# A change to a kernel

A Trainium2 kernel in Tile. Each change is traced through the code before it is run; then its result is given, and at the end why.

## The kernel

This version passes the check below. Lines that stand in the diff are not repeated here, as marked.

~~~python
from contextlib import ExitStack
import numpy as np
import concourse.bacc as bacc
import concourse.bass as bass
import concourse.tile as tile
from concourse import mybir
from concourse._compat import with_exitstack
from concourse.bass_utils import run_bass_kernel_spmd
from concourse.masks import make_identity
F32 = mybir.dt.float32
AF = mybir.ActivationFunctionType
ALU = mybir.AluOpType
PSUM = bass.MemoryType.PSUM
DRAM = bass.MemoryType.DRAM
HW = 56
L = HW * HW
C = 192
CP = 96
NT = 7
T = L // NT
RT = T // HW
D1 = 576
DC = 72
NCH = D1 // DC
LAGS = 2 * HW - 1
RPE = 32
LAMBDA = 0.95
DI = 384
# ... lines 29 to 48 stand in the diff
    nc = tc.nc
    B = out.shape[0]
    const = ctx.enter_context(tc.tile_pool(name="const", bufs=1))
    small = ctx.enter_context(tc.tile_pool(name="small", bufs=2))
    dram = ctx.enter_context(tc.tile_pool(name="dram", bufs=1, space=DRAM))
    def load(name, pool=const):
        t = pool.tile(list(a[name].shape), F32, name=name, tag=name)
        nc.sync.dma_start(t, a[name])
        return t
    ident = const.tile([128, 128], F32, name="ident")
    make_identity(nc, ident)
    gmat = load("gmat")
    eps = const.tile([128, 1], F32, name="eps")
    nc.vector.memset(eps, 1e-5)
    gstat = const.tile([CP, B, 2, 2], F32, name="gstat")
    x1d = [dram.tile([CP, 2, L], F32, name=f"x1d{b}") for b in range(B)]
    def group_stats(src, mean, rstd, ps_pool, tag):
        st = small.tile([CP, 2, NT, 6], F32, name="gst")
        mv = small.tile([CP, 2, 2], F32, name="gmv")
        for c in range(2):
            for t in range(NT):
                nc.vector.bn_stats(st[:, c, t, :], src[:, c, t * T : (t + 1) * T])
            nc.vector.bn_aggr(mv[:, c, :], st[:, c])
        pm = ps_pool.tile([CP, 2], F32, name="pm", tag=tag)
        nc.tensor.matmul(pm, gmat, mv[:, :, 0], start=True, stop=True)
        nc.vector.tensor_copy(mean, pm)
        dv = small.tile([CP, 2], F32, name="gdv")
        nc.vector.tensor_sub(dv, mv[:, :, 0], mean)
        nc.vector.tensor_mul(dv, dv, dv)
        nc.vector.tensor_add(dv, dv, mv[:, :, 1])
        pv = ps_pool.tile([CP, 2], F32, name="pv", tag=tag)
        nc.tensor.matmul(pv, gmat, dv, start=True, stop=True)
        sd = small.tile([CP, 2], F32, name="gsd")
        nc.scalar.activation(sd, pv, AF.Sqrt, bias=eps[:CP])
        nc.vector.reciprocal(rstd, sd)
    with ExitStack() as l0:
        w0 = l0.enter_context(tc.tile_pool(name="w0", bufs=1))
        big = l0.enter_context(tc.tile_pool(name="big", bufs=1))
        two = l0.enter_context(tc.tile_pool(name="two", bufs=2))
        ps = l0.enter_context(tc.tile_pool(name="ps", bufs=2, space=PSUM))
        po_pool = l0.enter_context(tc.tile_pool(name="po", bufs=1, space=PSUM))
        wq, wv, wp, wo = (load(n, w0) for n in ("q_wT", "v_wT", "p_wT", "o_wT"))
        qb, vb, pb = (load(n, w0) for n in ("q_b", "v_b", "p_b"))
        ob = load("o_b", w0)
        ad = dram.tile([2, D1, LAGS], F32, name="ad")
        td = dram.tile([2, HW, D1, HW], F32, name="td")
        with tc.tile_pool(name="rpe", bufs=1) as rp:
            lags = load("lags", rp)
            sl = load("slope", rp)
            nc.vector.tensor_scalar(sl, sl, 0.0, 1.0, ALU.max, ALU.min)
            nc.vector.tensor_scalar(sl, sl, 1.0 - LAMBDA, LAMBDA, ALU.mult, ALU.add)
            zero = rp.tile([DC, HW - 1], F32, name="zero")
            nc.vector.memset(zero, 0.0)
            decay = rp.tile([DC, NCH, LAGS], F32, name="decay")
            nc.vector.memset(decay[:, :, HW - 1 : HW], 1.0)
            for ch in range(NCH):
                nc.vector.tensor_tensor_scan(
                    decay[:, ch, HW:],
                    sl[:, ch : ch + 1].to_broadcast([DC, HW - 1]),
                    zero,
                    1.0,
                    ALU.mult,
                    ALU.add,
                )
                nc.vector.tensor_copy(decay[:, ch, HW - 2 :: -1], decay[:, ch, HW:])
            for ax, t in enumerate(("t1", "t2")):
                m = {n: load(f"{t}_{n}", rp) for n in ("w0", "b0", "ws", "bs", "wo", "bo")}
                r = rp.tile([RPE, LAGS], F32, name="r0", bufs=2)
                nc.scalar.activation(r, lags, AF.Relu, bias=m["b0"], scale=m["w0"])
                for i in range(3):
                    pr = ps.tile([RPE, LAGS], F32, name="pr", tag="proj")
                    nc.tensor.matmul(pr, m["ws"][:, i, :], r, start=True, stop=True)
                    r = rp.tile([RPE, LAGS], F32, name="r0", bufs=2)
                    nc.scalar.activation(r, pr, AF.Relu, bias=m["bs"][:, i : i + 1])
                am = rp.tile([DC, NCH, LAGS], F32, name="am", bufs=2)
                for ch in range(NCH):
                    pa = ps.tile([DC, LAGS], F32, name="pa", tag="proj")
                    nc.tensor.matmul(
                        pa, m["wo"][:, ch * DC : (ch + 1) * DC], r, start=True, stop=True
                    )
                    nc.vector.scalar_tensor_tensor(
                        am[:, ch, :], pa, m["bo"][:, ch : ch + 1], decay[:, ch, :], ALU.add, ALU.mult
                    )
                nc.sync.dma_start(ad[ax].rearrange("(c p) l -> p c l", p=DC), am)
                for j in range(HW):
                    eng = nc.sync if j % 2 else nc.scalar
                    eng.dma_start(td[ax, j], ad[ax, :, HW - 1 - j : LAGS - j])
        lh = [big.tile([120, DC, HW], F32, name=f"lh{i}") for i in range(2)]
        rh = [big.tile([120, DC, HW], F32, name=f"rh{i}") for i in range(2)]
        for t in lh + rh:
            nc.gpsimd.memset(t[32:64], 0.0)
        for b in range(B):
            acc = big.tile([CP, 2, L], F32, name="acc")
            for c in range(2):
                nc.sync.dma_start(acc[:, c, :], a["x"][b, c])
            mean = small.tile([CP, 2], F32, name="mean0")
            rstd = small.tile([CP, 2], F32, name="rstd0")
            group_stats(acc, mean, rstd, ps, "proj")
            xn = big.tile([CP, 2, L], F32, name="xn")
            for c in range(2):
                nc.vector.tensor_scalar(
                    xn[:, c], acc[:, c], mean[:, c : c + 1], rstd[:, c : c + 1], ALU.subtract, ALU.mult
                )
                nc.vector.tensor_scalar(acc[:, c], acc[:, c], ob[:, c : c + 1], None, ALU.add)
            def project(w, bias, ch, t, name):
                pp = ps.tile([DC, T], F32, name="pp", tag="proj")
                for c in range(2):
                    nc.tensor.matmul(
                        pp,
                        w[:, c, ch * DC : (ch + 1) * DC],
                        xn[:, c, t * T : (t + 1) * T],
                        start=(c == 0),
                        stop=(c == 1),
                    )
                s = two.tile([DC, T], F32, name=name)
                nc.scalar.activation(s, pp, AF.Silu, bias=bias[:, ch : ch + 1])
                return s
            for ch in range(NCH):
                lt, rt = lh[ch % 2], rh[ch % 2]
                nc.sync.dma_start(lt[0:HW], td[0, :, ch * DC : (ch + 1) * DC, :])
                nc.sync.dma_start(rt[64 : 64 + HW], td[1, :, ch * DC : (ch + 1) * DC, :])
                qv = two.tile([DC, L], F32, name="qv")
                for t in range(NT):
                    q = project(wq, qb, ch, t, "q")
                    v = project(wv, vb, ch, t, "v")
                    nc.vector.tensor_mul(qv[:, t * T : (t + 1) * T], q, v)
                for g in range(8):
                    pt = ps.tile([HW, 7, DC], F32, name="pt", tag="turn")
                    for i in range(7):
                        h = g * 7 + i
                        nc.tensor.transpose(
                            pt[:, i, :], qv[:, h * HW : (h + 1) * HW], ident[:DC, :DC]
                        )
                    nc.scalar.copy(
                        rt[0:HW, :, g * 7 : g * 7 + 7], pt.rearrange("p h d -> p d h")
                    )
                for g in range(8):
                    pt = ps.tile([HW, 7, DC], F32, name="pt", tag="turn")
                    for i in range(7):
                        nc.tensor.transpose(pt[:, i, :], qv[:, g * 7 + i :: HW], ident[:DC, :DC])
                    nc.vector.tensor_copy(
                        lt[64 : 64 + HW, :, g * 7 : g * 7 + 7], pt.rearrange("p w d -> p d w")
                    )
                o = big.tile([HW, DC, HW], F32, name="o")
                for g in range(DC // 9):
                    pz = ps.tile([HW, 9, HW], F32, name="pz", tag="toep")
                    for i in range(9):
                        d = g * 9 + i
                        nc.tensor.matmul(pz[:, i, :], lt[:, d, :], rt[:, d, :], start=True, stop=True)
                    if g % 2:
                        nc.vector.tensor_copy(o[:, g * 9 : g * 9 + 9, :], pz)
                    else:
                        nc.scalar.copy(o[:, g * 9 : g * 9 + 9, :], pz)
                for t in range(NT):
                    p = project(wp, pb, ch, t, "p")
                    pt = ps.tile([DC, T], F32, name="pt", tag="turn")
                    for i in range(RT):
                        nc.tensor.transpose(
                            pt[:, i * HW : (i + 1) * HW], o[:, :, t * RT + i], ident[:HW, :HW]
                        )
                    g = two.tile([DC, T], F32, name="g")
                    nc.vector.tensor_mul(g, p, pt)
                    po = po_pool.tile([CP, 2, 512], F32, name="po")
                    for c in range(2):
                        nc.tensor.matmul(
                            po[:, c, :T], wo[:, ch, c * CP : (c + 1) * CP], g, start=True, stop=True
                        )
                    sl_ = slice(t * T, (t + 1) * T)
                    nc.vector.tensor_add(acc[:, :, sl_], acc[:, :, sl_], po[:, :, :T])
# ... lines 218 to 232 stand in the diff
    nc.vector.tensor_scalar(anf, anf, -1.0, None, ALU.mult)
    ds = load("Ds", w1)
    dsum = w1.tile([128, NB], F32, name="dsum")
# ... lines 236 to 445 stand in the diff
    def split(v, p):
        v = np.asarray(v, np.float32)
        return t(np.swapaxes(v.reshape(-1, p, *v.shape[1:]), 0, 1))
    a = {}
    x = np.asarray(i["x"], np.float32)
    a["x"] = t(x.reshape(x.shape[0], L, 2, CP).transpose(0, 2, 3, 1))
    for n in "qvp":
        a[f"{n}_wT"] = split(np.asarray(i[f"L0_conv_{n}_w"]).T, CP)
        a[f"{n}_b"] = split(i[f"L0_conv_{n}_b"], DC)
    a["o_wT"] = split(np.asarray(i["L0_conv_o_w"]).T, DC)
    a["o_b"] = split(i["L0_conv_o_b"], CP)
    a["slope"] = split(np.asarray(i["L0_conv_slope"])[0], DC)
    for n in ("t1", "t2"):
        p = f"L0_conv_{n}_"
        a[f"{n}_w0"] = t(i[p + "w0"])
        a[f"{n}_b0"] = t(np.asarray(i[p + "b0"])[:, None])
        a[f"{n}_ws"] = t(np.asarray(i[p + "ws"]).transpose(2, 0, 1))
        a[f"{n}_bs"] = t(np.asarray(i[p + "bs"]).T)
        a[f"{n}_wo"] = t(np.asarray(i[p + "wo"]).T)
        a[f"{n}_bo"] = split(i[p + "bo"], DC)
    p = "L1_conv_"
    a["W_inT"] = split(np.asarray(i[p + "W_in"]).T, CP)
    a["conv_w"] = split(np.asarray(i[p + "conv_w"]).reshape(DI, 9), 128)
    for n in ("conv_b", "ln_w", "ln_b"):
        a[n] = split(i[p + n], 128)
# ... lines 471 to 479 stand in the diff
    a["Ds"] = t(np.asarray(i[p + "Ds"]).reshape(K, NB, 128).transpose(2, 0, 1))
    a["W_outT"] = split(np.asarray(i[p + "W_out"]).T, 128)
    a["gmat"] = np.kron(np.eye(CP // 6), np.full((6, 6), 1 / 6)).astype(np.float32)
    lag = np.arange(1 - HW, HW, dtype=np.float32)
    a["lags"] = t(np.broadcast_to(np.where(lag < 0, -HW - lag, lag), (RPE, LAGS)))
    return a
def kernel(**inputs):
    arrays = _laid_out(inputs)
    nc = bacc.Bacc("TRN2", target_bir_lowering=False, num_devices=1)
    aps = {
        n: nc.dram_tensor(f"in_{n}", v.shape, F32, kind="ExternalInput").ap() for n, v in arrays.items()
    }
    B = arrays["x"].shape[0]
    out = nc.dram_tensor("out_y", (B, 2, CP, L), F32, kind="ExternalOutput").ap()
    with tile.TileContext(nc) as tc:
        conv_kernel(tc, aps, out)
    r = run_bass_kernel_spmd(nc, [{f"in_{n}": v for n, v in arrays.items()}], core_ids=[0])
    y = np.asarray(r.results[0]["out_y"])
    return np.ascontiguousarray(y.transpose(0, 3, 1, 2)).reshape(B, HW, HW, C)
~~~

## The check

Each version is built for the chip and then run in the instruction-level simulator with its race detector on. The run must end, and the outputs must be finite and agree with the reference within bounds. A version can fail by a data race, a semaphore race, a deadlock, NaN or inf, wrong values, a read of memory that it has not written, or a refusal by the build. The simulator fills memory that was never written with NaN and refuses most reads of bytes that still belong to an earlier tile. Tile gives a tile its slot at its first write; tiles of one tag take their slots in the order in which the code first writes them, while other ready work may be reordered; a deadlock over slots is found when the kernel is built.

## Change 1, to the kernel above

~~~diff
--- before.py
+++ after.py
@@ -29,20 +29,20 @@
 NB = DI // 128
 K = 8
 N = 16
+HN = N // 2
 R = 12
-NC = 8
-LC = L // NC
-RC = LC // HW
 XR = 64
+W = 127
+NG = -(-L // (4 * W))
 DIRS = {
-    0: (False, 1, False),
-    4: (False, 1, True),
-    3: (False, 0, False),
-    7: (False, 0, True),
-    1: (True, 1, False),
-    6: (True, 1, False),
-    5: (True, 1, True),
-    2: (True, 1, True),
+    0: (0, False, 0),
+    4: (0, True, 2),
+    3: (1, False, 0),
+    7: (1, True, 2),
+    1: (2, False, 0),
+    6: (2, False, 1),
+    5: (2, True, 1),
+    2: (2, True, 2),
 }
 @with_exitstack
 def conv_kernel(ctx: ExitStack, tc: tile.TileContext, a: dict, out: bass.AP):
@@ -218,15 +218,9 @@
             group_stats(acc, gstat[:, b, :, 0], gstat[:, b, :, 1], ps, "proj")
             nc.sync.dma_start(x1d[b], acc)
     w1 = ctx.enter_context(tc.tile_pool(name="w1", bufs=1))
-    img = ctx.enter_context(tc.tile_pool(name="img", bufs=1))
-    scr = ctx.enter_context(tc.tile_pool(name="scr", bufs=1))
-    pre = ctx.enter_context(tc.tile_pool(name="pre", bufs=2))
-    wk = ctx.enter_context(tc.tile_pool(name="wk", bufs=3))
-    bcd = ctx.enter_context(tc.tile_pool(name="bcd", bufs=3, space=DRAM))
-    py = ctx.enter_context(tc.tile_pool(name="py", bufs=2, space=PSUM))
-    pm = ctx.enter_context(tc.tile_pool(name="pm", bufs=2, space=PSUM))
-    win, xpw, wout = load("W_inT", w1), load("x_proj", w1), load("W_outT", w1)
-    cw, cb, lnw, lnb = (load(n, w1) for n in ("conv_w", "conv_b", "ln_w", "ln_b"))
+    xpw = load("x_proj", w1)
+    cw, cb, lnw, lnb, pxb = (load(n, w1) for n in ("conv_w", "conv_b", "ln_w", "ln_b", "px_bias"))
+    diag = load("diag", w1)
     an = load("A_logs", w1)
     anf = an.rearrange("p k d n -> p (k d n)")
     nc.scalar.activation(anf, anf, AF.Exp)
@@ -236,210 +230,400 @@
     nc.vector.tensor_reduce(
         dsum, ds.rearrange("p k d -> p d k"), mybir.AxisListType.X, ALU.add
     )
-    ones = w1.tile([128, 128], F32, name="ones")
-    nc.vector.memset(ones, 1.0 / DI)
-    dts = [w1.tile([R + 1, LC], F32, name=f"dts{i}") for i in range(2)]
-    for t in dts:
-        nc.gpsimd.memset(t, 1.0)
-    def lines(t, c0, cols, flip, n_lines, parity):
-        i0 = c0 + (parity - c0) % 2
-        n = (c0 + n_lines - i0 + 1) // 2
-        v = t.rearrange("p d (h w) -> p d h w", w=HW)
-        if cols:
-            v = v.rearrange("p d h w -> p d w h")
-        v = v[:, :, i0 : i0 + 2 * n - 1 : 2, :]
-        return v[:, :, :, ::-1] if flip else v
+    xod = [[dram.tile([128, NB, L], F32, name=f"xo{b}_{o}") for o in range(3)] for b in range(B)]
+    yod = [[dram.tile([128, NB, L], F32, name=f"yo{b}_{o}") for o in range(3)] for b in range(B)]
+    def halves(t):
+        return t.rearrange("p d (h w) -> p d h w", w=HW)
     for b in range(B):
-        def normed(t):
-            x1 = pre.tile([CP, 2, T], F32, name="x1", tag="xs")
+        def normed(pool, t):
+            x1 = pool.tile([CP, 2, T], F32, name="x1")
             nc.sync.dma_start(x1, x1d[b][:, :, t * T : (t + 1) * T])
-            xn = pre.tile([CP, 2, T], F32, name="x1n", tag="du")
+            xn = pool.tile([CP, 2, T], F32, name="x1n")
             for c in range(2):
                 nc.vector.tensor_scalar(
                     xn[:, c], x1[:, c], gstat[:, b, c, 0:1], gstat[:, b, c, 1:2], ALU.subtract, ALU.mult
                 )
             return x1, xn
-        xc = img.tile([128, NB, L], F32, name="xc")
-        for d in range(NB):
-            xp = scr.tile([128, HW + 2, HW + 2], F32, name="xp", tag="scr")
-            for edge in (xp[:, 0, :], xp[:, HW + 1, :], xp[:, :, 0], xp[:, :, HW + 1]):
-                nc.gpsimd.memset(edge, 0.0)
+        with ExitStack() as st:
+            one = st.enter_context(tc.tile_pool(name="prep1", bufs=1))
+            pre = st.enter_context(tc.tile_pool(name="prep", bufs=2))
+            pm = st.enter_context(tc.tile_pool(name="pp", bufs=4, space=PSUM))
+            win = one.tile([CP, 2, 2 * DI], F32, name="win")
+            nc.sync.dma_start(win, a["W_inT"])
+            xp = [one.tile([128, HW + 2, HW + 2], F32, name=f"xp{d}") for d in range(NB)]
+            dg = one.tile([128, NB, 9, 128], F32, name="dg")
+            for d in range(NB):
+                for edge in (xp[d][:, 0, :], xp[d][:, HW + 1, :], xp[d][:, :, 0], xp[d][:, :, HW + 1]):
+                    nc.gpsimd.memset(edge, 0.0)
+                for j in range(9):
+                    nc.vector.tensor_scalar(
+                        dg[:, d, j, :], ident, cw[:, d, j : j + 1], None, ALU.mult
+                    )
             for t in range(NT):
-                _, xn = normed(t)
-                pp = pm.tile([128, T], F32, name="pp", tag="pm")
+                _, xn = normed(pre, t)
+                for d in range(NB):
+                    pp = pm.tile([128, T], F32, name="pp")
+                    for c in range(2):
+                        nc.tensor.matmul(
+                            pp, win[:, c, d * 128 : (d + 1) * 128], xn[:, c], start=(c == 0), stop=(c == 1)
+                        )
+                    nc.scalar.copy(
+                        xp[d][:, 1 + t * RT : 1 + (t + 1) * RT, 1 : HW + 1],
+                        pp.rearrange("p (h w) -> p h w", w=HW),
+                    )
+            xc = one.tile([128, NB, L], F32, name="xc")
+            xcv = xc.rearrange("p d (h w) -> p d h w", w=HW)
+            for t in range(NT):
+                for d in range(NB):
+                    pc = pm.tile([128, RT, HW], F32, name="pc", tag="pp")
+                    for j in range(9):
+                        dy, dx = divmod(j, 3)
+                        nc.tensor.matmul(
+                            pc,
+                            dg[:, d, j, :],
+                            xp[d][:, t * RT + dy : t * RT + dy + RT, dx : dx + HW],
+                            start=(j == 0),
+                            stop=(j == 8),
+                        )
+                    nc.scalar.activation(
+                        xc[:, d, t * T : (t + 1) * T],
+                        pc.rearrange("p h w -> p (h w)"),
+                        AF.Silu,
+                        bias=cb[:, d : d + 1],
+                    )
+                for o in range(2):
+                    xo = pre.tile([128, NB, T], F32, name=f"xo{o}")
+                    for par in range(2):
+                        src = xcv[:, :, t * RT + par : (t + 1) * RT : 2, :]
+                        dst = halves(xo)[:, :, par::2, :]
+                        if par != o:
+                            src = src[:, :, :, ::-1]
+                        if o:
+                            nc.gpsimd.tensor_copy(dst, src)
+                        else:
+                            nc.vector.tensor_copy(dst, src)
+                    nc.sync.dma_start(xod[b][o][:, :, t * T : (t + 1) * T], xo)
+            xct = xcv.rearrange("p d h w -> p d w h")
+            for t in range(NT):
+                xo = pre.tile([128, NB, T], F32, name="xo2", tag="xo0")
+                for par in range(2):
+                    src = xct[:, :, t * RT + par : (t + 1) * RT : 2, :]
+                    dst = halves(xo)[:, :, par::2, :]
+                    if par:
+                        nc.gpsimd.tensor_copy(dst, src[:, :, :, ::-1])
+                    else:
+                        nc.vector.tensor_copy(dst, src)
+                nc.sync.dma_start(xod[b][2][:, :, t * T : (t + 1) * T], xo)
+        with ExitStack() as st:
+            one = st.enter_context(tc.tile_pool(name="scan1", bufs=1))
+            pre = st.enter_context(tc.tile_pool(name="front", bufs=2))
+            one_ = st.enter_context(tc.tile_pool(name="front1", bufs=1))
+            blk = st.enter_context(tc.tile_pool(name="blk", bufs=4))
+            hp = st.enter_context(tc.tile_pool(name="hp", bufs=5))
+            cbp = st.enter_context(tc.tile_pool(name="cbp", bufs=2))
+            cdp = st.enter_context(tc.tile_pool(name="cdp", bufs=3, space=DRAM))
+            pb = st.enter_context(tc.tile_pool(name="pb", bufs=3, space=PSUM))
+            pmisc = st.enter_context(tc.tile_pool(name="pmisc", bufs=1, space=PSUM))
+            pyp = st.enter_context(tc.tile_pool(name="pyp", bufs=1, space=PSUM))
+            ysn = one.tile([128, NB, L], F32, name="ysn")
+            das = [one.tile([128, 2, HN, W + 1], F32, name=f"da{i}") for i in range(3)]
+            for t in das:
+                nc.gpsimd.memset(t[:, :, :, 0], 0.0)
+            yp2 = [pyp.tile([128, 2, 256], F32, name="yps")]
+            n_da = 0
+            def front(k, g):
+                o, rev, _ = DIRS[k]
+                nch = 4 if g < L // (4 * W) else 1
+                u0 = g * 4 * W
+                n = nch * W
+                m = min(n, L - u0)
+                p0 = L - u0 - m if rev else u0
+                f = {"nch": nch, "m": m, "u0": u0, "p0": p0}
+                xs = pre.tile([128, NB, 4 * W], F32, name="xs")
+                lo = n - m if rev else 0
+                if m < n:
+                    z = slice(0, n - m) if rev else slice(m, n)
+                    nc.gpsimd.memset(xs[:, :, z], 0.0)
+                nc.sync.dma_start(xs[:, :, lo : lo + m], xod[b][o][:, :, p0 : p0 + m])
+                f["xs"] = xs
+                def turned(v):
+                    return v[..., ::-1] if rev else v
+                px = pmisc.tile([XR, 512], F32, name="px", tag="misc")
+                for d in range(NB):
+                    nc.tensor.matmul(
+                        px[:, :n], xpw[:, d, k, :], xs[:, d, :n], start=(d == 0), stop=(d == NB - 1)
+                    )
+                pxs = pre.tile([XR, 4 * W], F32, name="pxs")
+                nc.scalar.activation(pxs[:, :n], turned(px[:, :n]), AF.Identity, bias=pxb)
+                yield f
+                dtw = f_dtw[k]
+                delta = pre.tile([128, NB, 4 * W], F32, name="delta")
+                for d in range(NB):
+                    pd = pmisc.tile([128, 512], F32, name="pd", tag="misc")
+                    nc.tensor.matmul(
+                        pd[:, :n], dtw[:, d * 128 : (d + 1) * 128], pxs[0 : R + 1, :n], start=True, stop=True
+                    )
+                    nc.scalar.activation(delta[:, d, :n], pd[:, :n], AF.Softplus)
+                f["delta"] = delta
+                yield f
+                cd = cdp.tile([2, N, 2 * W], F32, name="cd")
+                ns = (nch + 1) // 2
+                w2 = n // ns
+                f["cb"] = []
+                for s in range(ns):
+                    nc.sync.dma_start(cd[s, :, :w2], pxs[48 : 48 + N, s * w2 : (s + 1) * w2])
+                def broadcast(s):
+                    cbt = cbp.tile([128, N, 2 * W], F32, name="cbt")
+                    nc.sync.dma_start(
+                        cbt[:, :, :w2],
+                        cd[s : s + 1, :, :w2].to_broadcast([128, N, w2]),
+                    )
+                    f["cb"].append(cbt)
+                broadcast(0)
+                yield f
+                du = one_.tile([128, NB, 4 * W], F32, name="du")
+                nc.vector.tensor_mul(du[:, :, :n], delta[:, :, :n], turned(xs[:, :, :n]))
+                f["dut"], f["bd"] = [], []
+                for c in range(nch):
+                    pt = pmisc.tile([W, 512], F32, name="pt", tag="misc")
+                    for d in range(NB):
+                        nc.tensor.transpose(
+                            pt[:, d * 128 : (d + 1) * 128], du[:, d, c * W : (c + 1) * W], ident
+                        )
+                    nc.tensor.transpose(
+                        pt[:, DI : DI + XR], pxs[:, c * W : (c + 1) * W], ident[:XR, :XR]
+                    )
+                    dut = blk.tile([W, DI + N], F32, name="dut")
+                    nc.scalar.copy(dut[:, :DI], pt[:, :DI])
+                    nc.scalar.copy(dut[:, DI:], pt[:, DI + 32 : DI + 32 + N])
+                    bd = blk.tile([W, N, 64], F32, name="bd")
+                    nc.vector.tensor_tensor(
+                        bd,
+                        diag[:W].rearrange("p (o j) -> p o j", o=1).to_broadcast([W, N, 64]),
+                        dut[:, DI:].rearrange("p (n o) -> p n o", o=1).to_broadcast([W, N, 64]),
+                        ALU.mult,
+                    )
+                    f["dut"].append(dut)
+                    f["bd"].append(bd)
+                    yield f
+                if ns > 1:
+                    broadcast(1)
+                    yield f
+            def sums(job):
+                k, f, d, s, w, hs, yp = job
+                o, rev, place = DIRS[k]
+                ncs = w // W
+                for half in range(2):
+                    for n in range(HN):
+                        nc.tensor.matmul(
+                            yp[:, :w],
+                            ident,
+                            hs[half][:, :ncs, n, 1:],
+                            start=(half == 0 and n == 0),
+                            stop=(half == 1 and n == HN - 1),
+                        )
+                v0 = s * 2 * W
+                m = min(w, f["m"] - v0)
+                p0 = f["p0"] + (f["m"] - v0 - m if rev else v0)
+                src = yp[:, :m]
+                if rev:
+                    src = src[:, ::-1]
+                dst = ysn[:, d, p0 : p0 + m]
+                if k == 0:
+                    nc.vector.scalar_tensor_tensor(
+                        dst, f["xs"][:, d, v0 : v0 + m], dsum[:, d : d + 1], src, ALU.mult, ALU.add
+                    )
+                elif place == 0:
+                    nc.scalar.copy(dst, src)
+                elif place == 1:
+                    nc.vector.tensor_add(dst, dst, src)
+                else:
+                    if d == 0:
+                        f["yo"] = one.tile([128, NB, 2 * W], F32, name="yo")
+                    yo = f["yo"]
+                    nc.vector.tensor_add(yo[:, d, :m], dst, src)
+                    if d == NB - 1:
+                        nc.sync.dma_start(yod[b][o][:, :, p0 : p0 + m], yo[:, :, :m])
+            f_dtw = {}
+            def get_dtw(k):
+                t = pre.tile([R + 1, DI], F32, name="dtw")
+                nc.sync.dma_start(t, a["dt_w"][:, k, :])
+                f_dtw[k] = t
+            stream = [(k, g) for k in DIRS for g in range(NG)]
+            get_dtw(0)
+            gen = front(*stream[0])
+            for f in gen:
+                pass
+            pending = []
+            n_job = 0
+            for i, (k, g) in enumerate(stream):
+                nxt = None
+                nf = None
+                if i + 1 < len(stream):
+                    if stream[i + 1][1] == 0:
+                        get_dtw(stream[i + 1][0])
+                    nxt = front(*stream[i + 1])
+                if g == 0:
+                    carry = one.tile([128, NB, N], F32, name="carry", bufs=2)
+                    nc.gpsimd.memset(carry, 0.0)
+                nch = f["nch"]
+                ns = (nch + 1) // 2
+                for s in range(ns):
+                    ncs = nch // ns
+                    w = ncs * W
+                    for d in range(NB):
+                        hs, dts = [], []
+                        for half in range(2):
+                            da = das[n_da % 3]
+                            n_da += 1
+                            for n in range(HN):
+                                src = f["delta"][:, d, s * 2 * W : s * 2 * W + w]
+                                nc.scalar.activation(
+                                    da[:, :ncs, n, 1:],
+                                    src.rearrange("p (c t) -> p c t", t=W),
+                                    AF.Exp,
+                                    scale=an[:, k, d, half * HN + n : half * HN + n + 1],
+                                )
+                            dts.append(da)
+                            hs.append(hp.tile([128, 2, HN, W + 1], F32, name="h"))
+                        for c in range(ncs):
+                            dut, bd = f["dut"][2 * s + c], f["bd"][2 * s + c]
+                            for half in range(2):
+                                bx = pb.tile([128, HN, W + 1], F32, name="bx")
+                                prev = (
+                                    hs[half][:, c - 1, :, W]
+                                    if c
+                                    else carry[:, d, half * HN : half * HN + HN]
+                                )
+                                nc.scalar.copy(bx[:, :, 0], prev)
+                                for q in range(2):
+                                    n0 = half * HN + 4 * q
+                                    for r in range(2):
+                                        rows = slice(64 * r, min(64 * r + 64, W))
+                                        nr = rows.stop - rows.start
+                                        nc.tensor.matmul(
+                                            bx[:, 4 * q : 4 * q + 4, 1 + 64 * r : 1 + 64 * r + nr],
+                                            dut[rows, d * 128 : (d + 1) * 128],
+                                            bd[rows, n0 : n0 + 4, :nr],
+                                            start=True,
+                                            stop=True,
+                                        )
+                                nc.vector.tensor_tensor_scan(
+                                    hs[half][:, c].rearrange("p n t -> p (n t)"),
+                                    dts[half][:, c].rearrange("p n t -> p (n t)"),
+                                    bx.rearrange("p n t -> p (n t)"),
+                                    0.0,
+                                    ALU.mult,
+                                    ALU.add,
+                                )
+                        for half in range(2):
+                            h = hs[half]
+                            if g < NG - 1:
+                                nc.scalar.copy(
+                                    carry[:, d, half * HN : half * HN + HN], h[:, ncs - 1, :, W]
+                                )
+                            nc.gpsimd.tensor_tensor(
+                                h[:, :ncs, :, 1:],
+                                h[:, :ncs, :, 1:],
+                                f["cb"][s][:, half * HN : half * HN + HN, :w].rearrange(
+                                    "p n (c t) -> p c n t", t=W
+                                ),
+                                ALU.mult,
+                            )
+                        pending.append((k, f, d, s, w, hs, yp2[0][:, n_job % 2, :]))
+                        n_job += 1
+                        if len(pending) > 1:
+                            sums(pending.pop(0))
+                        if nxt is not None:
+                            nf = next(nxt, nf)
+                if nxt is not None:
+                    for nf in nxt:
+                        pass
+                f = nf
+            while pending:
+                sums(pending.pop(0))
+        with ExitStack() as st:
+            one = st.enter_context(tc.tile_pool(name="ln1", bufs=1))
+            wk = st.enter_context(tc.tile_pool(name="ln", bufs=2))
+            pm = st.enter_context(tc.tile_pool(name="lnp", bufs=2, space=PSUM))
+            py = st.enter_context(tc.tile_pool(name="lny", bufs=1, space=PSUM))
+            win = one.tile([CP, 2, 2 * DI], F32, name="win")
+            nc.sync.dma_start(win, a["W_inT"])
+            wout = one.tile([128, NB, C], F32, name="wout")
+            nc.sync.dma_start(wout, a["W_outT"])
+            ones = one.tile([128, 128], F32, name="ones")
+            nc.vector.memset(ones, 1.0 / DI)
+            yc2 = one.tile([128, NB, L], F32, name="y2")
+            nc.sync.dma_start(yc2, yod[b][2])
+            y2 = yc2.rearrange("p d (w h) -> p d w h", h=HW)
+            for t in range(NT):
+                pos = slice(t * T, (t + 1) * T)
+                x1, xn = normed(wk, t)
+                ya = wk.tile([128, NB, T], F32, name="ya")
+                yb = wk.tile([128, NB, T], F32, name="yb")
+                nc.sync.dma_start(ya, yod[b][0][:, :, pos])
+                nc.sync.dma_start(yb, yod[b][1][:, :, pos])
+                y = wk.tile([128, NB, T], F32, name="y")
+                for par in range(2):
+                    va, vb = (halves(v)[:, :, par::2, :] for v in (ya, yb))
+                    if par:
+                        va = va[:, :, :, ::-1]
+                    else:
+                        vb = vb[:, :, :, ::-1]
+                    nc.vector.tensor_add(halves(y)[:, :, par::2, :], va, vb)
+                for par in range(2):
+                    vy = halves(y)[:, :, :, par::2]
+                    rows = slice(t * RT, (t + 1) * RT)
+                    if par:
+                        hi = HW - 1 - t * RT
+                        v = y2[:, :, 1::2, hi - RT + 1 : hi + 1][:, :, :, ::-1]
+                    else:
+                        v = y2[:, :, 0::2, rows]
+                    nc.vector.tensor_add(vy, vy, v.rearrange("p d w h -> p d h w"))
+                p1 = pm.tile([128, T], F32, name="p1", tag="pm")
+                for d in range(NB):
+                    nc.tensor.matmul(p1, ones, y[:, d], start=(d == 0), stop=(d == NB - 1))
+                yc = wk.tile([128, NB, T], F32, name="yc")
+                for d in range(NB):
+                    nc.vector.tensor_sub(yc[:, d], y[:, d], p1)
+                sq = wk.tile([128, NB, T], F32, name="sq")
+                nc.scalar.activation(sq, yc, AF.Square)
+                p2 = pm.tile([128, T], F32, name="p2", tag="pm")
+                for d in range(NB):
+                    nc.tensor.matmul(p2, ones, sq[:, d], start=(d == 0), stop=(d == NB - 1))
+                rs = wk.tile([128, T], F32, name="rs")
+                nc.scalar.activation(rs, p2, AF.Sqrt, bias=eps)
+                nc.vector.reciprocal(rs, rs)
+                pz = py.tile([128, NB, 512], F32, name="pz")
+                for d in range(NB):
+                    for c in range(2):
+                        nc.tensor.matmul(
+                            pz[:, d, :T],
+                            win[:, c, DI + d * 128 : DI + (d + 1) * 128],
+                            xn[:, c],
+                            start=(c == 0),
+                            stop=(c == 1),
+                        )
+                sz = wk.tile([128, NB, T], F32, name="sz", tag="sq")
+                nc.scalar.activation(sz, pz[:, :, :T], AF.Silu)
+                for d in range(NB):
+                    nc.vector.tensor_mul(yc[:, d], yc[:, d], rs)
+                    nc.vector.tensor_scalar(
+                        yc[:, d], yc[:, d], lnw[:, d : d + 1], lnb[:, d : d + 1], ALU.mult, ALU.add
+                    )
+                nc.vector.tensor_mul(yc, yc, sz)
+                po = py.tile([128, 2, 512], F32, name="po")
                 for c in range(2):
-                    nc.tensor.matmul(
-                        pp, win[:, c, d * 128 : (d + 1) * 128], xn[:, c], start=(c == 0), stop=(c == 1)
-                    )
-                nc.scalar.copy(
-                    xp[:, 1 + t * RT : 1 + (t + 1) * RT, 1 : HW + 1],
-                    pp.rearrange("p (h w) -> p h w", w=HW),
-                )
-            dg = scr.tile([128, 9, 128], F32, name="dg")
-            for j in range(9):
-                nc.vector.tensor_scalar(dg[:, j, :], ident, cw[:, d, j : j + 1], None, ALU.mult)
-            for t in range(NT):
-                pc = pm.tile([128, RT, HW], F32, name="pc", tag="pm")
-                for j in range(9):
-                    dy, dx = divmod(j, 3)
-                    nc.tensor.matmul(
-                        pc,
-                        dg[:, j, :],
-                        xp[:, t * RT + dy : t * RT + dy + RT, dx : dx + HW],
-                        start=(j == 0),
-                        stop=(j == 8),
-                    )
-                nc.scalar.activation(
-                    xc[:, d, t * T : (t + 1) * T],
-                    pc.rearrange("p h w -> p (h w)"),
-                    AF.Silu,
-                    bias=cb[:, d : d + 1],
-                )
-        y = img.tile([128, NB, L], F32, name="y")
-        for d in range(NB):
-            nc.scalar.activation(y[:, d], xc[:, d], AF.Copy, scale=dsum[:, d : d + 1])
-        pending = None
-        def drain():
-            nonlocal pending
-            if pending is None:
-                return
-            yp, k, c0 = pending
-            cols, back, _ = DIRS[k]
-            for parity in range(2):
-                dst = lines(y, c0, cols, parity == back, RC, parity)
-                i0 = (parity - c0) % 2
-                src = yp[:, :, :LC].rearrange("p d (l w) -> p d l w", w=HW)[:, :, i0::2, :]
-                nc.vector.tensor_add(dst, dst, src)
-            pending = None
-        step = 0
-        for k, (cols, back, rev) in DIRS.items():
-            dtw = pre.tile([R + 1, DI], F32, name="dtw")
-            nc.sync.dma_start(dtw, a["dt_w"][:, k, :])
-            carry = pre.tile([128, N, NB], F32, name="carry")
-            order = list(range(NC))
-            if rev:
-                order.reverse()
-            for nth, ci in enumerate(order):
-                c0 = ci * RC
-                xs = pre.tile([128, NB, LC], F32, name="xs")
-                xsl = xs.rearrange("p d (l w) -> p d l w", w=HW)
-                for parity in range(2):
-                    i0 = (parity - c0) % 2
-                    nc.gpsimd.tensor_copy(
-                        xsl[:, :, i0::2, :], lines(xc, c0, cols, parity == back, RC, parity)
-                    )
-                px = pm.tile([XR, LC], F32, name="px", tag="pm")
-                for d in range(NB):
-                    nc.tensor.matmul(
-                        px, xpw[:, d, k, :], xs[:, d], start=(d == 0), stop=(d == NB - 1)
-                    )
-                bcs = pre.tile([2 * N, LC], F32, name="bcs")
-                nc.scalar.copy(bcs, px[32 : 32 + 2 * N])
-                bc_dram = bcd.tile([2 * N, LC], F32, name="bc_dram")
-                nc.sync.dma_start(bc_dram, bcs)
-                dt = dts[step % 2]
-                step += 1
-                nc.scalar.copy(dt[0:R], px[0:R])
-                tmp = scr.tile([128, 3, NB, LC], F32, name="tmp", tag="scr")
-                e, u, ln = tmp[:, 0], tmp[:, 1], tmp[:, 2]
-                delta = pre.tile([128, NB, LC], F32, name="delta")
-                du = pre.tile([128, NB, LC], F32, name="du")
-                for d in range(NB):
-                    pd = pm.tile([128, LC], F32, name="pd", tag="pm")
-                    nc.tensor.matmul(
-                        pd, dtw[:, d * 128 : (d + 1) * 128], dt, start=True, stop=True
-                    )
-                    nc.scalar.activation(e[:, d], pd, AF.Abs)
-                    nc.scalar.activation(delta[:, d], pd, AF.Relu)
-                nc.scalar.activation(e, e, AF.Exp, scale=-1.0)
-                nc.scalar.activation(ln, e, AF.Ln, bias=1.0)
-                nc.scalar.activation(u, e, AF.Copy, bias=1.0)
-                nc.vector.scalar_tensor_tensor(u, u, 1.0, e, ALU.subtract, ALU.subtract)
-                nc.vector.tensor_sub(ln, ln, u)
-                nc.vector.tensor_add(delta, delta, ln)
-                nc.vector.tensor_mul(du, delta, xs)
-                yp = py.tile([128, NB, 512], F32, name="yp")
-                for n in range(N):
-                    if n % 2 == 0:
-                        bc = wk.tile([128, 2, 2, LC], F32, name="bc")
-                        nc.sync.dma_start(
-                            bc.rearrange("p a c l -> p (a c l)"),
-                            bc_dram[2 * n : 2 * n + 4, :]
-                            .rearrange("(o r) l -> o (r l)", o=1)
-                            .to_broadcast([128, 4 * LC]),
-                        )
-                    bn, cn = (
-                        bc[:, n % 2, j : j + 1, :].to_broadcast([128, NB, LC]) for j in range(2)
-                    )
-                    da = wk.tile([128, NB, LC], F32, name="da")
-                    h = wk.tile([128, NB, LC], F32, name="h")
-                    for d in range(NB):
-                        nc.scalar.activation(da[:, d], delta[:, d], AF.Exp, scale=an[:, k, d, n : n + 1])
-                    nc.vector.tensor_tensor(h, du, bn, ALU.mult)
-                    for d in range(NB):
-                        hd, dd = h[:, d], da[:, d]
-                        if rev:
-                            hd, dd = hd[:, ::-1], dd[:, ::-1]
-                        first = carry[:, n, d : d + 1] if nth else 0.0
-                        nc.vector.tensor_tensor_scan(hd, dd, hd, first, ALU.mult, ALU.add)
-                    if nth < NC - 1:
-                        nc.gpsimd.tensor_copy(carry[:, n, :], h[:, :, 0 if rev else LC - 1])
-                    nc.vector.tensor_tensor(h, h, cn, ALU.mult)
                     for d in range(NB):
                         nc.tensor.matmul(
-                            yp[:, d, :LC], ident, h[:, d], start=(n == 0), stop=(n == N - 1)
-                        )
-                    if n == 1:
-                        drain()
-                pending = (yp, k, c0)
-        drain()
-        for t in range(NT):
-            pos = slice(t * T, (t + 1) * T)
-            x1, xn = normed(t)
-            p1 = pm.tile([128, T], F32, name="p1", tag="pm")
-            for d in range(NB):
-                nc.tensor.matmul(p1, ones, y[:, d, pos], start=(d == 0), stop=(d == NB - 1))
-            yc = wk.tile([128, NB, T], F32, name="yc", tag="h")
-            for d in range(NB):
-                nc.vector.tensor_sub(yc[:, d], y[:, d, pos], p1)
-            sq = wk.tile([128, NB, T], F32, name="sq", tag="da")
-            nc.scalar.activation(sq, yc, AF.Square)
-            p2 = pm.tile([128, T], F32, name="p2", tag="pm")
-            for d in range(NB):
-                nc.tensor.matmul(p2, ones, sq[:, d], start=(d == 0), stop=(d == NB - 1))
-            rs = wk.tile([128, T], F32, name="rs", tag="bc")
-            nc.scalar.activation(rs, p2, AF.Sqrt, bias=eps)
-            nc.vector.reciprocal(rs, rs)
-            pz = py.tile([128, NB, 512], F32, name="pz", tag="yp")
-            for d in range(NB):
-                for c in range(2):
-                    nc.tensor.matmul(
-                        pz[:, d, :T],
-                        win[:, c, DI + d * 128 : DI + (d + 1) * 128],
-                        xn[:, c],
-                        start=(c == 0),
-                        stop=(c == 1),
-                    )
-            sz = wk.tile([128, NB, T], F32, name="sz", tag="da")
-            nc.scalar.activation(sz, pz[:, :, :T], AF.Silu)
-            for d in range(NB):
-                nc.vector.tensor_mul(yc[:, d], yc[:, d], rs)
-                nc.vector.tensor_scalar(
-                    yc[:, d], yc[:, d], lnw[:, d : d + 1], lnb[:, d : d + 1], ALU.mult, ALU.add
-                )
-            nc.vector.tensor_mul(yc, yc, sz)
-            po = py.tile([128, NB, 512], F32, name="po", tag="yp")
-            for c in range(2):
-                for d in range(NB):
-                    nc.tensor.matmul(
-                        po[:CP, c, :T],
-                        wout[:, d, c * CP : (c + 1) * CP],
-                        yc[:, d],
-                        start=(d == 0),
-                        stop=(d == NB - 1),
-                    )
-            nc.vector.tensor_add(x1, x1, po[:CP, 0:2, :T])
-            nc.sync.dma_start(out[b].rearrange("c p l -> p c l")[:, :, pos], x1)
+                            po[:CP, c, :T],
+                            wout[:, d, c * CP : (c + 1) * CP],
+                            yc[:, d],
+                            start=(d == 0),
+                            stop=(d == NB - 1),
+                        )
+                nc.vector.tensor_add(x1, x1, po[:CP, 0:2, :T])
+                nc.sync.dma_start(out[b].rearrange("c p l -> p c l")[:, :, pos], x1)
 def _laid_out(i):
     def t(v):
         return np.ascontiguousarray(np.asarray(v, np.float32))
@@ -471,9 +655,11 @@
     xw = np.asarray(i[p + "x_proj_weight"], np.float32)
     padded = np.zeros((K, XR, DI), np.float32)
     padded[:, :R] = xw[:, :R]
-    padded[:, 32::2] = xw[:, R : R + N]
-    padded[:, 33::2] = xw[:, R + N :]
+    padded[:, 32 : 32 + N] = xw[:, R : R + N]
+    padded[:, 48 : 48 + N] = xw[:, R + N :]
     a["x_proj"] = t(padded.reshape(K, XR, NB, 128).transpose(3, 2, 0, 1))
+    a["px_bias"] = t((np.arange(XR) == R)[:, None])
+    a["diag"] = t(np.arange(128)[:, None] % 64 == np.arange(64))
     dw = np.asarray(i[p + "dt_projs_weight"], np.float32).transpose(2, 0, 1)
     a["dt_w"] = t(np.concatenate([dw, np.asarray(i[p + "dt_projs_bias"], np.float32)[None]], 0))
     a["A_logs"] = t(np.asarray(i[p + "A_logs"]).reshape(K, NB, 128, N).transpose(2, 0, 1, 3))
~~~

### Trace

1. The diff, hunk by hunk.
   - Constants: HN=8, W=127, NG=ceil(3136/508)=7. `DIRS` becomes (order, reversed, placement).
   - Pools: img, scr, py and bcd go. `pxb` and `diag` are loaded into w1. DRAM tiles `xod` and `yod` are added.
   - Prep scope: `pp` has 4 PSUM buffers, the three `xp` images are resident, `xc` is formed, and three serpentine orders are written to `xod`.
   - Scan scope: `front` makes xs, pxs, delta, cbt, dut and bd. `das`, `hs`, `carry`, `bx` (3 buffers) and `yps` are new. `sums` evacuates into `ysn`, `yo` and `yod`.
   - LN scope: reads `yod`, merges the orders, normalises and projects.
   - Host: B goes to rows 32..47, C to 48..63, and px_bias and diag are new.

2. Do the orders match the old ones? Old k=0 flipped parity 1. The new o=0 flips where `par != o`, so also parity 1. Old k=3 flipped parity 0, and o=1 flips par 0. The column order o=2 flips par 1. t*RT is even, so local parity equals absolute parity. The merge flips `va` at par 1 and `vb` at par 0. For columns at t=6, hi=55-48=7, giving slice 0:8 reversed, in bounds. These agree.

3. Reversal and tail. At g=6, nch=1, n=127 and m=3136-3048=88. For rev, p0=0 and lo=39; xs[0:39] is set to 0 and `turned` puts those zeros last. Both parts of xs[:n] have a writer. In `sums` with f.m=508, s=1: v0=254, m=254, p0 offset 0. Correct. ysn is written by k=0, 3 and 1 over all of L before placements 1 and 2 read it.

4. Bias row. Padded weight row 12 is zero and px_bias is 1 there, so pxs row 12 is 1 and meets the bias row of dt_w. `pxs[0:13]` against `dtw` [13,384] fits.

5. Is the flattened scan right? da column 0 is memset to 0 and bx column 0 holds the previous state, so each row of 128 restarts from its own carry. Both copies of `h[..., W]` come ahead of the GpSimd multiply in the code, and the multiply's write to the same bytes is a tracked WAR. The GpSimd multiply touches only h and cbt, both SBUF. The scan takes one PSUM input, within VectorE's limit.

6. Slots. hp has 5: job j's second tile reuses the first tile of job j-2, whose `sums` ran during j-1. cbp has 2: the next `broadcast(0)` comes at the third generator call, after s=0, d=2 has used cb[0]. blk has 4: the fourth call comes after s=1, d=0, so dut[0] and bd[0] are finished. The sixth takes index 2 after the last d, and index 3 follows in the exhaust loop. For xs, `front(i+2)` starts lazily, after the pending job of group i has been popped. No cycle of slots appears.

7. PSUM space. bx is 8*128*4=4096 B, two banks, times 3 gives 6. pmisc 1, yps 1. Total 8, exactly full. Prep uses 4. LN uses 2+3+2=7.

8. SBUF in the scan scope, padded to 32 B: ysn 37632, das 24576, yo 3072, carry 384, front 2*(6112+2048+6112+1536)=31616, du 6112, blk 4*(1600+4096)=22784, hp 40960, cbt 32512. Sum 199648. Outer: const 1056, small 1024, w1 8320, making 10400. Total 210048 against about 208 KiB. It fits by about 2,800 B.

9. yps holds two 254-column accumulators in one bank. Does a start in one clear the other's bits? The 16 matmuls of a job are written together and the other half is only being read, so no group is open twice in code order. PE writes against ACT or DVE reads of that bank are ordered by Tile's bank tracking.

10. The bx matmuls, first trip: c=0, half=0, q=0, so n0=0.
   - r=0: `rows` = 0:64. The output is `bx[:, 0:4, 1:65]`, with `dut[0:64, ...]` stationary.
   - r=1: `rows` = 64:127. The output is `bx[:, 0:4, 65:128]`, with `dut[64:127, ...]` stationary.
   bx[:, 0:4, :] is 512 fp32, one bank, and M=128 covers all four quadrants. q=1 does the same in the second bank. Values are sound: disjoint columns, and `start=True` on both with nothing accumulated later. Diag with p%64 selects t=64r+j.

11. Are the two r matmuls ordered well enough? Contractions of 64 and 63 rows start at SBUF partitions 0 and 64. The Trainium skill's page "TensorE: Matmul & The Clock Gate" says the row position follows the operands' start partition, and such tiles run concurrently, starting about 4 ns apart. These are two row tiles. The skill's "PSUM — Partial Sum Buffer" says different row tiles may not write one bank at the same time, that two such writes into one bank × quadrant raise the collision error at 4 or more columns, and that disjoint columns of a bank do not help. Here each matmul writes 4*64=256 or 4*63=252 columns.

12. What could close it? A semaphore between r=0 and r=1 would. Both are TensorE instructions on one bx tile, and Tile gives two TensorE instructions queue order only; its bank safety excludes exactly two row tiles sharing a bank. No read or other engine's instruction stands between the pair. Completion in program order does not stop the writes overlapping in time. A middle trip (c=1, half=1, q=1) and the last group (g=6, ncs=1) have the same pair. The question stays open and becomes a finding.

13. Does other code share the pattern? The pt group mixes 128-row transposes with one of 64 rows from partition 0, not two row tiles of one mode. Passing-code transposes use 56 or 72 rows from partition 0, and its Toeplitz matmuls use 120 rows, one tile. Only bx uses bases 0 and 64 into one bank.

14. Remaining places. `AF.Softplus` replaces the Abs/Exp/Ln composition; the Trainium skill does not say whether it is served, so no verdict rests on it. The `sums` matmul has a flat output of 254 columns and a [2,127] moving operand: counts agree. The cd DMAs write and read one tracked DRAM tile. In LN, every wk tile is written before it is read.

15. Weighing. Arithmetic, slots and space close, space narrowly. The one unclosed access is the r=0/r=1 pair into one bx bank, present from the first scan chunk and independent of data. The expected failure is a PSUM bank conflict between row tiles. The lesser risks are Softplus support and the margin of about 2,800 B.

Verdict before the run: it fails with a data race (chance of passing: 30 in 100).

### Result

The version failed with a data race.

~~~text
PsumBankConflict: PSUM bank conflict (core 0): PE WRITE(bx_30624) and the earlier PE WRITE(bx_30624) both use PSUM bank 0, partitions 0-31, and nothing orders them: the earlier instruction is PE instruction #19244 and engine PE is only synchronized with PE instructions through #19243. PSUM collision: two Tensor Engine matmuls from different row tiles (stationary operands at SBUF partitions 0 and 64, tiling mode 64x128) write the same PSUM bank quadrant (partitions 0-127 and 0-127) without ordering. The PE array runs different row tiles of one tiling mode concurrently; on trn2 this is NRT error 1004 (PSUM_COLLISION) at 4 or more fp32 columns per matmul and silently wrong sums at 1-2 columns.
Prior Instruction I-30626 :  PE Matmult wait:S[DVE_49]>=2583 out=[dt.float32@bx_30624_set+1:[[1024, 128], [128, 4], [1, 64]]] in=[dt.float32@bd_30570_set:[[1024, 64], [1, 256]], dt.float32@dut_30567_set:[[400, 64], [1, 128]]] start_tensor_calc=True stop_tensor_calc=True tile_size=(64, 128) tile_position=(0, 0) 
Current Instruction I-30627 :  PE Matmult out=[dt.float32@bx_30624_set+65:[[1024, 128], [128, 4], [1, 63]]] in=[dt.float32@bd_30570_set+65536:[[1024, 63], [64, 4], [1, 63]], dt.float32@dut_30567_set+25600:[[400, 63], [1, 128]]] start_tensor_calc=True stop_tensor_calc=True tile_size=(64, 128) tile_position=(64, 0) 
~~~

## Trying a fix

Step 11 found it: I-30626 and I-30627 are its r=0 and r=1 matmuls, with stationary rows at partitions 0 and 64, both in PSUM bank 0 of bx_30624. PE #19244 is the unordered earlier write. The repair must put a completed cross-engine dependency between the two.

~~~diff
--- before.py
+++ after.py
@@ -496,10 +496,11 @@
                                     else carry[:, d, half * HN : half * HN + HN]
                                 )
-                                nc.scalar.copy(bx[:, :, 0], prev)
-                                for q in range(2):
-                                    n0 = half * HN + 4 * q
-                                    for r in range(2):
-                                        rows = slice(64 * r, min(64 * r + 64, W))
-                                        nr = rows.stop - rows.start
+                                for r in range(2):
+                                    if r:
+                                        nc.scalar.copy(bx[:, :, 0], prev)
+                                    rows = slice(64 * r, min(64 * r + 64, W))
+                                    nr = rows.stop - rows.start
+                                    for q in range(2):
+                                        n0 = half * HN + 4 * q
                                         nc.tensor.matmul(
                                             bx[:, 4 * q : 4 * q + 4, 1 + 64 * r : 1 + 64 * r + nr],
~~~

Both r=0 matmuls now precede the ScalarE carry copy, which touches both banks of bx, and both r=1 matmuls follow it. Tile's bank ordering makes ScalarE wait for PE and PE wait for ScalarE, so r=0 completes before r=1. Space is unchanged and no slot cycle appears. The bytes are disjoint, so the cure rests on bank tracking. A later fault, such as interleaved groups in yps, may still be hidden. Chance of passing: 77 in 100.

The patched version passed the check.

The run confirms that the patch cures the fault: the ScalarE copy into column 0 now orders the r=0 writes before the r=1 writes, and both diagonal halves stay. It was not run on a chip. It gives up starting the two row tiles together. The tries say "The repair must put a completed cross-engine dependency between the two", but one row tile or separate banks would also do. The code shows no other place to mend.

## Why change 1 failed

The rule comes from the PSUM and TensorE skill pages: two matmuls from different row tiles of one tiling mode may not write one PSUM bank × quadrant at the same time, and queue order on TensorE does not keep them apart.

Before the change there was no `bx`. Tile's ordering between engines had no such pair to cover, because the old scan's matmuls read `xpw` with `xs`, `dtw` with `dt`, or `ident` with `h[:, d]`, each from partition 0, so no two of them lie in separate row tiles.

A chip would meet the fault too: each write is far wider than the 4 columns at which the pages give the collision error.

The trace in hindsight. Step 11 decided it, with the two row bases and the shared bank, and step 12 found no wait between the pair. One detail of step 1 is wrong: it lists `carry` as new, though the old scan already had a `carry` tile of another shape; nothing in the verdict rests on it. The space sum recounts to 210048 bytes of about 208 KiB, the PSUM total to 8 banks, and the tail to 88 columns with 39 zeroed. Step 8 rested in part on a batch size that is not printed, through `gstat`. The tight margin was no failure.

Step 14 left `AF.Softplus` open. The patched version keeps it and passed, so the build and the simulator accept it; its behaviour on a chip is not settled by that. Steps 6 and 9, on slots and on the two halves of `yps`, hold against the printed code, and the patched version passed with those pools and `yp2` unchanged.

To carry over. When a change issues matmuls whose operands start at different partitions, check whether the resulting row tiles of one tiling mode write the same PSUM bank × quadrant with no wait for the first write's completion between them. Disjoint columns and TensorE queue order do not protect them.
